# A change to a kernel

A Trainium2 kernel in Tile for eight cores. Each change is traced through the code before it is run; then its result is given, and at the end why.

## The inputs

From the reference program:

~~~python
kernel_name = 'mk_cond_resid_d4_seqx_r2_4bebe5'
~~~

The reference program's inputs, by name, type and shape, before any split over the cores:

~~~text
x: bfloat16 [32, 128, 2048]
cond_128: bfloat16 [32, 128]
fside_S_0: bfloat16 [128]
L0_cond_W0: bfloat16 [128, 128]
L0_cond_b0: bfloat16 [128]
L0_cond_W1: bfloat16 [128, 128]
L0_cond_b1: bfloat16 [128]
L0_cond_W2: bfloat16 [128, 8]
L0_cond_b2: bfloat16 [8]
L0_cond_weight: bfloat16 [8, 128, 128, 1]
L0_cond_bias_k: bfloat16 [8, 128]
L1_cond_weight: bfloat16 [128, 32, 9]
L1_cond_c_weight: bfloat16 [128, 128]
L2_cond_W0: bfloat16 [128, 128]
L2_cond_b0: bfloat16 [128]
L2_cond_W1: bfloat16 [128, 128]
L2_cond_b1: bfloat16 [128]
L2_cond_W2: bfloat16 [128, 8]
L2_cond_b2: bfloat16 [8]
L2_cond_weight: bfloat16 [8, 128, 128, 1]
L2_cond_bias_k: bfloat16 [8, 128]
L3_cond_W0: bfloat16 [128, 128]
L3_cond_b0: bfloat16 [128]
L3_cond_W1: bfloat16 [128, 128]
L3_cond_b1: bfloat16 [128]
L3_cond_W2: bfloat16 [128, 8]
L3_cond_b2: bfloat16 [8]
L3_cond_weight: bfloat16 [8, 128, 128, 1]
L3_cond_bias_k: bfloat16 [8, 128]
~~~

## The kernel

This version passes the check below.

~~~python
from contextlib import ExitStack
from concourse import mybir
from concourse.libnrt import PhysicalAddress, get_dma_mask_from_physical, logical_to_physical_core_id
from concourse.masks import make_identity
BF = mybir.dt.bfloat16
F32 = mybir.dt.float32
ACT = mybir.ActivationFunctionType
ALU = mybir.AluOpType
AX = mybir.AxisListType
ET = mybir.EngineType
NB = 4
H = 2048
X0 = 272
X1 = 1040
CH = 2 * [8 * [256]] + [[256, 256, 256, 256, 512, 512], [256, 512, 512, 512, 256]]
STEPS = [(b, sum(c[:j]), n, j == 0, j == len(c) - 1) for b, c in enumerate(CH) for j, n in enumerate(c)]
ROUNDS = [(b, 256 * i, 256) for b in (0, 1) for i in range(8)] + [(2, 0, 256), (2, 256, 256), (2, 512, 256), (2, 768, 256), (2, 1024, 512), (2, 1536, 512)] + [
    (3, 0, 256), (3, 256, 512), (3, 768, 512), (3, 1280, 768)]
SPLIT = 8
NEAR, FAR = 3 * 16, 4 * 8
NETS = {0: "L0", 2: "L2", 3: "L3"}
def input_shard_spec():
    return {
        "x": (("core_a", "core_b", "hbm"), None, None),
        "cond_128": (("core_a", "core_b", "hbm"), None),
    }
def kernel(tc, ins, outs):
    nc = tc.nc
    x, out = ins["x"], outs[0]
    V, S, T, G = nc.vector, nc.scalar, nc.tensor, nc.gpsimd
    with (
        tc.sbuf_pool(name="sbuf", bufs=1) as P,
        tc.sbuf_pool(name="work", bufs=3) as W,
        tc.psum_pool(name="ps", bufs=8) as PS,
        nc.allow_non_contiguous_dma(reason="a transposed 4 x 128 load and columns"),
        ExitStack() as stack,
        tc.manual_schedule(engines={ET.PE, ET.Activation, ET.DVE, ET.Pool, ET.SP}),
    ):
        recv = [P.tile([128, 7, n], BF, name=f"recv{i}") for i, (_, _, n) in enumerate(ROUNDS)]
        mine = [P.tile([128, H], BF, name=f"mine{b}") for b in range(NB)]
        def bank(name, dtype=F32):
            return PS.tile([128, 512 if dtype == F32 else 1024], dtype, name=name, tag="p")
        zero = P.tile([128, 512], BF, name="zero")
        V.memset(zero[:], 0.0)
        ident = P.tile([128, 128], BF, name="ident")
        dummy = P.tile([128, 1], BF, name="dummy")
        onesK = P.tile([128, 128], BF, name="onesK")
        V.memset(onesK[:], 1.0 / 128)
        xt = P.tile([128, NB, H + 2], BF, name="xt")
        V.memset(xt[:, :, 0:1], 0.0)
        V.memset(xt[:, :, H + 1 : H + 2], 0.0)
        Z = P.tile([128, NB, 2, H + 8], BF, name="Z")
        V.memset(Z[:, :, :, 0:4], 0.0)
        V.memset(Z[:, :, :, H + 3 : H + 8], 0.0)
        wd = P.tile([128, 10, 2, 32], BF, name="wd")
        V.memset(wd[:, 9, :, :], 0.0)
        E2 = P.tile([128, NB, 136], BF, name="E2")
        V.memset(E2[:], 0.0)
        bk = {g: P.tile([128, 128], BF, name=f"bk_{g}") for g in NETS}
        for g in NETS:
            V.memset(bk[g][:], 0.0)
        mask16 = P.tile([128, 16], BF, name="mask16")
        mask64 = P.tile([128, 128], BF, name="mask64")
        V.memset(mask64[:, 64:128], 0.0)
        gm = P.tile([128, 2], F32, name="gm")
        def load(eng, name, shape, src):
            t = P.tile(shape, BF, name=name)
            eng.dma_start(out=t[:], in_=src)
            return t
        col = lambda k: ins[k][:].unsqueeze(1)
        wview = lambda n: ins[f"{n}_cond_weight"][:, :, :, :].rearrange("k (h l) i one -> (k h) (l i one)", l=8)
        w0, w1, w2, b0, b1, b2, wt = ({} for _ in range(7))
        def lw0(e, g): w0[g] = load(e, f"w0_{g}", [128, 128], ins[f"{NETS[g]}_cond_W0"][:, :])
        def lw1(e, g): w1[g] = load(e, f"w1_{g}", [128, 128], ins[f"{NETS[g]}_cond_W1"][:, :])
        def lw2(e, g): w2[g] = load(e, f"w2_{g}", [128, 8], ins[f"{NETS[g]}_cond_W2"][:, :])
        def lb0(e, g): b0[g] = load(e, f"b0_{g}", [128, 1], col(f"{NETS[g]}_cond_b0"))
        def lb1(e, g): b1[g] = load(e, f"b1_{g}", [128, 1], col(f"{NETS[g]}_cond_b1"))
        def lb2(e, g): b2[g] = load(e, f"b2_{g}", [128, 8], ins[f"{NETS[g]}_cond_b2"][:].unsqueeze(0).broadcast_to([128, 8]))
        def lwt(e, g): wt[g] = load(e, f"wt_{g}", [128, 1024], wview(NETS[g]))
        def lbk(e, g): e.dma_start(out=bk[g][:].rearrange("(k h) c -> k h c", h=16)[:, 0, :], in_=ins[f"{NETS[g]}_cond_bias_k"][:, :])
        Y = nc.sync
        condT = load(Y, "condT", [128, NB], ins["cond_128"][:, :].rearrange("b d -> d b"))
        S.activation(dummy[:], zero[:, 0:1], ACT.Gelu)
        lw0(Y, 0)
        lw1(Y, 0)
        lw2(Y, 0)
        lb2(Y, 0)
        lw0(Y, 2)
        lw0(Y, 3)
        lwt(Y, 0)
        lw1(Y, 2)
        lw1(Y, 3)
        wn = load(Y, "wn", [128, 288], ins["L1_cond_weight"][:, :, :].rearrange("o i t -> o (i t)"))
        lw2(Y, 2)
        lw2(Y, 3)
        Y.dma_start(out=xt[:, 0, 1 : 1 + X0], in_=x[0][:, 0:X0])
        lwt(Y, 3)
        lwt(Y, 2)
        lbk(Y, 2)
        lbk(Y, 3)
        Y.dma_start(out=xt[:, 0, 1 + X0 : 1 + X1], in_=x[0][:, X0:X1])
        Y.dma_start(out=xt[:, 0, 1 + X1 : 1 + H], in_=x[0][:, X1:H])
        Y.dma_start(out=xt[:, 1, 1 : 1 + H], in_=x[1])
        Y.dma_start(out=xt[:, 2, 1 : 1025], in_=x[2][:, 0:1024])
        lb0(G, 0)
        lb1(G, 0)
        lb0(G, 2)
        lb0(G, 3)
        G.affine_select(out=ident[:], in_=zero[:, 0:128], compare_op=ALU.not_equal, fill=1.0, base=0, pattern=[[-1, 128]],
                        channel_multiplier=1)
        lb1(G, 2)
        lb1(G, 3)
        lb2(G, 2)
        lb2(G, 3)
        lbk(G, 0)
        cwn = load(G, "cwn", [128, 128], ins["L1_cond_c_weight"][:, :])
        fs = load(G, "fs", [128, 1], col("fside_S_0"))
        maskk = P.tile([128, 8], F32, name="maskk")
        with nc.allow_low_precision(reason="sums of one 1 and zeros"):
            V.tensor_reduce(out=maskk[:], in_=ident[:].rearrange("p (k j) -> p k j", j=16), axis=AX.X, op=ALU.add)
            V.tensor_reduce(out=mask16[:], in_=ident[:].rearrange("p (k j) -> p j k", j=16), axis=AX.X, op=ALU.add)
        cc = stack.enter_context(tc.collective(replica_groups=[list(range(8))], shared_outs=[t[:] for t in recv], sems=len(ROUNDS) + SPLIT))
        w2x, b2x = {}, {}
        def more_masks():
            with nc.allow_low_precision(reason="sums of one 1 and zeros"):
                V.tensor_reduce(out=mask64[:, 0:64], in_=ident[:].rearrange("p (k j) -> p j k", j=64), axis=AX.X, op=ALU.add)
            V.tensor_reduce(out=gm[:], in_=maskk[:].rearrange("p (a g j) -> p g a j", g=2, j=2), axis=AX.XY, op=ALU.add)
        def widen(g):
            widen_w(g)
            widen_b(g)
        def wider(out, src, g, name):
            out[g] = P.tile([128, 128], BF, name=f"{name}{g}")
            V.tensor_copy(out=out[g][:].rearrange("p (k j) -> p k j", j=16), in_=src[g][:].unsqueeze(2).broadcast_to([128, 8, 16]))
        def widen_w(g):
            wider(w2x, w2, g, "w2x")
        def widen_b(g):
            wider(b2x, b2, g, "b2x")
        def fill(k, n=128):
            for _ in range(k):
                T.matmul(junk[:, 0:n], lhsT=zero[:, 0:128], rhs=zero[:, 0:n], start=True, stop=True)
        def mm_h(ps, ws, g, rhs):
            T.matmul(ps, lhsT=ws[g][:], rhs=rhs, start=True, stop=True)
        def mm_lg(lg, g, h2, b0, b1):
            n = b1 - b0
            for b in range(b0, b1):
                T.matmul(lg[:, b - b0, 0:8], lhsT=h2[:, b : b + 1].broadcast_to([128, 128]), rhs=w2[g][:], start=b == b0, stop=False)
            T.matmul(lg[:, :, 8], lhsT=w2x[g][:], rhs=h2[:, b0:b1], start=False, stop=False)
            T.matmul(lg[:, :, 0:8], lhsT=onesK[:], rhs=b2[g][:].unsqueeze(1).broadcast_to([128, n, 8]), start=False, stop=False)
            T.matmul(lg[:, :, 8], lhsT=b2x[g][:], rhs=onesK[:, 0:n], start=False, stop=True)
        rr = {}
        for tag, n in (("0", 4), ("b", 8)):
            rr[tag] = P.tile([128, n, 10], F32, name=f"rr{tag}")
            V.memset(rr[tag][:, :, 8:9], -4.0)
        def soft_sub(lg, n, tag):
            mx = P.tile([128, n], F32, name=f"mx{tag}")
            V.reduce_max(out=mx[:], in_=lg[:, :, 0:8], axis=AX.X)
            th = P.tile([128, n, 9], F32, name=f"th{tag}")
            V.tensor_tensor(out=th[:], in0=lg, in1=mx[:].unsqueeze(2).broadcast_to([128, n, 9]), op=ALU.subtract)
            return th
        def soft_tanh(th):
            S.activation(th[:], th[:], ACT.Tanh, scale=-0.5)
        def plus_1(th):
            V.tensor_scalar(out=th[:], in0=th[:], scalar1=1.0, scalar2=None, op0=ALU.add)
        def spread(dst, tag, u, v):
            n = v - u
            V.scalar_tensor_tensor(out=dst, in0=rr[tag][:, u:v, 9:10].broadcast_to([128, n, 16]), scalar=-0.5,
                                   in1=mask16[:].unsqueeze(1).broadcast_to([128, n, 16]), op0=ALU.add, op1=ALU.mult)
        def soft_sum(rs, part):
            V.reduce_sum(out=rs, in_=part, axis=AX.X)
            V.reciprocal(out=rs, in_=rs)
        rs0 = P.tile([128, NB], F32, name="rs0")
        rsb = P.tile([128, 8], F32, name="rsb")
        view9 = lambda t, n: t[:, 0 : 9 * n].rearrange("p (b k) -> p b k", k=9)
        E2v = E2[:, :, 7:135].rearrange("p b (j e) -> p b j e", e=8)[:, :, :, 0]
        L0 = P.tile([128, NB, 16], BF, name="L0")
        L3 = P.tile([128, NB, 16], BF, name="L3")
        BT = P.tile([128, NB, 128], BF, name="BT")
        c0 = P.tile([128, 2, NB], F32, name="c0")
        cw = P.tile([128, 5, 128], BF, name="cw")
        cwc = P.tile([128, 128], BF, name="cwc")
        cb = P.tile([128, NB], F32, name="cb")
        A2 = P.tile([128, NB, 128], BF, name="A2")
        A3T = P.tile([128, NB, 128], BF, name="A3T")
        MT = P.tile([128, NB, 128], BF, name="MT")
        a2 = P.tile([128, NB], BF, name="a2")
        a3 = P.tile([128, NB], F32, name="a3")
        d = P.tile([128, NB], F32, name="d")
        h1 = {g: P.tile([128, NB], BF, name=f"h1_{g}") for g in NETS}
        h2 = {g: P.tile([128, NB], BF, name=f"h2_{g}") for g in NETS}
        def agg_t(dst, g, rhs):
            for l in range(8):
                T.matmul(dst[..., l], lhsT=wt[g][:, 128 * l : 128 * l + 128], rhs=rhs, start=True, stop=True)
        def agg_n(dst, b):
            for l in range(8):
                T.matmul(dst, lhsT=E2[:, b, 7 - l : 135 - l], rhs=wt[2][:, 128 * l : 128 * l + 128], start=(l == 0), stop=(l == 7))
        def plus_i(dst, src, r):
            V.scalar_tensor_tensor(out=dst, in0=src, scalar=r, in1=ident[:], op0=ALU.mult, op1=ALU.add)
        zps, yps, y1s, ops = {}, {}, {}, {}
        def span(i):
            b, h0, n, first, last = STEPS[i]
            return b, h0, n, 3 if first else h0 + 8, H + 4 if last else h0 + n + 8
        def s1(i):
            if i >= len(STEPS):
                return
            b, h0, n, lo, hi = span(i)
            zp = zps[i] = [bank("zp0"), bank("zp1")]
            for q in range(2):
                for s in range(2):
                    T.matmul(zp[q][64 * s : 64 * s + 64, 0 : hi - lo], lhsT=BT[:, b, 64 * q : 64 * q + 64],
                             rhs=xt[:, b, lo - 3 + s : hi - 3 + s], start=True, stop=True)
        def addb(eng, dst, src, bias):
            if eng is S:
                S.activation(dst, src, ACT.Identity, bias=bias)
            else:
                V.tensor_scalar(out=dst, in0=src, scalar1=bias, scalar2=None, op0=ALU.add)
        def zev(i, engs):
            if i >= len(STEPS):
                return
            b, h0, n, lo, hi = span(i)
            zp = zps[i]
            for q in range(2):
                addb(engs[q], Z[:, b, q, lo:hi], zp[q][:, 0 : hi - lo], c0[:, q, b : b + 1])
            if lo == 3:
                if b == 0:
                    G.memset(Z[0:64, b, :, 3:4], 0.0)
                else:
                    S.activation(Z[0:64, b, :, 3:4], zero[0:64, 0:2].unsqueeze(2), ACT.Copy)
            if hi == H + 4:
                S.activation(Z[64:128, b, :, H + 3 : H + 4], zero[64:128, 0:2].unsqueeze(2), ACT.Copy)
        def conv(i, p0=0, p1=5):
            if i >= len(STEPS):
                return
            b, h0, n, lo, hi = span(i)
            if p0 == 0:
                yps[i] = bank("yp")
            for p in range(p0, p1):
                for q in range(2):
                    T.matmul(yps[i][64 * q : 64 * q + 64, 0:n], lhsT=cw[:, p, 64 * q : 64 * q + 64],
                             rhs=Z[:, b, q, h0 + 2 * p : h0 + 2 * p + n], start=(p == 0), stop=(p == 4))
        def halves(engs, n):
            return [(engs[0], 0, n)] if len(engs) == 1 else [(engs[0], 0, n // 2), (engs[1], n // 2, n)]
        def y1ev(i, engs):
            b, h0, n, lo, hi = span(i)
            y1 = y1s[i] = W.tile([128, 512], BF, name="y1")
            for e, u, v in halves(engs, n):
                addb(e, y1[:, u:v], yps[i][:, u:v], cb[:, b : b + 1])
        def s3(i):
            if i < 0:
                return
            b, h0, n, lo, hi = span(i)
            op = ops[i] = bank("op")
            for q in range(2):
                T.matmul(op[64 * q : 64 * q + 64, 0:n], lhsT=MT[:, b, 64 * q : 64 * q + 64], rhs=y1s[i][:, 0:n], start=True, stop=True)
        def oev(i, engs):
            if i < 0:
                return
            b, h0, n, lo, hi = span(i)
            for e, u, v in halves(engs, n):
                addb(e, mine[b][:, h0 + u : h0 + v], ops[i][:, u:v], d[:, b : b + 1])
        junk = bank("junk")
        fill(5, 512)
        sa, la, sb, sc = bank("sa"), bank("la"), bank("sb"), bank("sc")
        lg0 = view9(la, 4)
        def hidden1(ps, g):
            mm_h(ps[:, 0:4], w0, g, condT[:])
            S.activation(h1[g][:], ps[:, 0:4], ACT.Gelu, bias=b0[g][:])
        def hidden2(ps, g):
            mm_h(ps[:, 4:8], w1, g, h1[g][:])
            S.activation(h2[g][:], ps[:, 4:8], ACT.Gelu, bias=b1[g][:])
        hidden1(sa, 0)
        fill(4)
        hidden2(sa, 0)
        widen(0)
        fill(5)
        mm_lg(lg0, 0, h2[0], 0, 4)
        hidden1(sb, 2)
        fill(3)
        hidden1(sc, 3)
        th0 = soft_sub(lg0, NB, "0")
        soft_tanh(th0)
        more_masks()
        fill(7)
        hidden2(sb, 2)
        fill(4)
        hidden2(sc, 3)
        fill(2)
        plus_1(th0)
        V.reciprocal(out=rr["0"][:, :, 9], in_=th0[:, :, 8])
        V.reciprocal(out=rr["0"][:, :, 0:8], in_=th0[:, :, 0:8])
        spread(L0[:], "0", 0, 4)
        soft_sum(rs0[:], rr["0"][:, :, 0:9])
        ap0 = bank("ap0")
        agg_t(ap0[:].rearrange("p (b h l) -> p b h l", b=NB, l=8), 0, L0[:])
        def make_bt(b):
            plus_i(BT[:, b, :], ap0[:, 128 * b : 128 * b + 128], rs0[:, b : b + 1])
        widen_w(2)
        widen_b(2)
        widen_w(3)
        widen_b(3)
        make_bt(0)
        wn3 = wn[:].rearrange("o (i t) -> o t i", t=9)
        S.activation(wd[:, 0:9, 0, :], wn3, ACT.Copy, scale=gm[:, 0:1])
        S.activation(wd[:, 0:9, 1, :], wn3, ACT.Copy, scale=gm[:, 1:2])
        fill(8)
        lb = bank("lb")
        lgb = view9(lb, 8)
        mm_lg(lgb[:, 0:4, :], 2, h2[2], 0, 4)
        mm_lg(lgb[:, 4:8, :], 3, h2[3], 0, 4)
        thb = soft_sub(lgb, 8, "b")
        soft_tanh(thb)
        tps = [bank("tpa"), bank("tpb")]
        for p in range(5):
            t = tps[p // 3][:, 128 * (p % 3) : 128 * (p % 3) + 128]
            T.matmul(t, lhsT=wd[:, 2 * p : 2 * p + 2, :, :].rearrange("o s g i -> o (s g i)"), rhs=ident[:], start=True, stop=p != 2)
            if p == 2:
                T.matmul(t, lhsT=mask64[:], rhs=ident[:], start=False, stop=True)
        S.activation(cw[:, 0:3, :], tps[0][:, 0:384].rearrange("p (t o) -> p t o", o=128), ACT.Copy)
        S.activation(cw[:, 3:5, :], tps[1][:, 0:256].rearrange("p (t o) -> p t o", o=128), ACT.Copy)
        cpb = sa[:, 16:24].rearrange("p (q b) -> p q b", q=2)
        for q in range(2):
            for s in range(2):
                T.matmul(cpb[64 * s : 64 * s + 64, q, :], lhsT=bk[0][:, 64 * q : 64 * q + 64], rhs=L0[:, :, 0], start=True, stop=True)
        s1(0)
        by_b = lambda t, u, v: t.rearrange("p (g b) k -> p g b k", g=2)[:, :, u:v, :]
        V.tensor_tensor(out=c0[:], in0=cpb, in1=rs0[:].unsqueeze(1).broadcast_to([128, 2, NB]), op=ALU.mult)
        plus_1(thb)
        V.reciprocal(out=rr["b"][:, :, 9], in_=thb[:, :, 8])
        spread(L3[:], "b", 4, 8)
        spread(E2v, "b", 0, 4)
        V.reciprocal(out=by_b(rr["b"][:], 0, 1)[:, :, :, 0:8], in_=by_b(thb[:], 0, 1)[:, :, :, 0:8])
        rsv = rsb[:].rearrange("p (g b) -> p g b", g=2)
        soft_sum(rsv[:, :, 0:1], by_b(rr["b"][:], 0, 1)[:, :, :, 0:9])
        zev(0, (S, S))
        fill(6)
        p3, pa, pc = bank("p3"), bank("pa"), bank("pc")
        agg_t(p3[:].rearrange("p (b h l) -> p b h l", b=NB, l=8), 3, L3[:])
        def make_a3(b):
            plus_i(A3T[:, b, :], p3[:, 128 * b : 128 * b + 128], rsb[:, 4 + b : 5 + b])
        make_a3(0)
        tq = bank("tq", BF)
        T.transpose(tq[:, 0:128], cwn[:], ident[:])
        S.activation(cwc[:], tq[:, 0:128], ACT.Copy)
        agg_n(pa[:, 0:128], 0)
        plus_i(A2[:, 0, :], pa[:, 0:128], rsb[:, 0:1])
        T.matmul(sa[:, 24:28], lhsT=cwc[:], rhs=condT[:], start=True, stop=True)
        S.activation(cb[:], sa[:, 24:28], ACT.Identity, bias=fs[:])
        T.matmul(pc[:, 0:4], lhsT=bk[2][:], rhs=E2[:, :, 7], start=True, stop=True)
        T.matmul(pc[:, 4:8], lhsT=bk[3][:], rhs=L3[:, :, 0], start=True, stop=True)
        V.tensor_tensor(out=a2[:, 0:1], in0=pc[:, 0:1], in1=rsb[:, 0:1], op=ALU.mult)
        V.tensor_tensor(out=a3[:, 0:1], in0=pc[:, 4:5], in1=rsb[:, 4:5], op=ALU.mult)
        make_bt(1)
        s1(1)
        zev(1, (S, S))
        conv(0)
        T.matmul(pa[:, 128:256], lhsT=A2[:, 0, :], rhs=A3T[:, 0, :], start=True, stop=True)
        T.matmul(pc[:, 8:9], lhsT=A3T[:, 0, :], rhs=a2[:, 0:1], start=True, stop=True)
        S.activation(MT[:, 0, :], pa[:, 128:256], ACT.Copy)
        conv(1, 0, 3)
        y1ev(0, (V,))
        V.tensor_tensor(out=d[:, 0:1], in0=pc[:, 8:9], in1=a3[:, 0:1], op=ALU.add)
        s3(0)
        oev(0, (V,))
        conv(1, 3, 5)
        y1ev(1, (S,))
        s1(2)
        zev(2, (S, V))
        bg = {}
        def br_sum():
            V.reciprocal(out=by_b(rr["b"][:], 1, 4)[:, :, :, 0:8], in_=by_b(thb[:], 1, 4)[:, :, :, 0:8])
            V.reduce_sum(out=rsv[:, :, 1:4], in_=by_b(rr["b"][:], 1, 4)[:, :, :, 0:9], axis=AX.X)
            V.reciprocal(out=rsv[:, :, 1:4], in_=rsv[:, :, 1:4])
            V.tensor_tensor(out=a2[:, 1:4], in0=pc[:, 1:4], in1=rsb[:, 1:4], op=ALU.mult)
            V.tensor_tensor(out=a3[:, 1:4], in0=pc[:, 5:8], in1=rsb[:, 5:8], op=ALU.mult)
        def br_a2(b):
            p2 = bg["p2", b] = bank("a2r")
            agg_n(p2[:, 0:128], b)
        def br_a2ev(b):
            plus_i(A2[:, b, :], bg["p2", b][:, 0:128], rsb[:, b : b + 1])
        def br_mt(b):
            p = bg["mt", b] = bank("mtr")
            T.matmul(p[:, 0:128], lhsT=A2[:, b, :], rhs=A3T[:, b, :], start=True, stop=True)
            T.matmul(p[:, 128:129], lhsT=A3T[:, b, :], rhs=a2[:, b : b + 1], start=True, stop=True)
        def br_mtev(b):
            p = bg["mt", b]
            S.activation(MT[:, b, :], p[:, 0:128], ACT.Copy)
            V.tensor_tensor(out=d[:, b : b + 1], in0=p[:, 128:129], in1=a3[:, b : b + 1], op=ALU.add)
        outv = out[:, :, :].rearrange("(r b) p n -> b p r n", b=NB)
        pieces = {3: (2, 1024), 5: (2, 1536), 7: (3, 0), 8: (3, 512), 9: (3, 1024), 10: (3, 1536)}
        def results(rounds, first):
            for arm in tc.SwitchCoreId([ET.Pool, ET.SP], n=512):
                rank = arm.logical % 8
                if rank == 0:
                    if first:
                        nc.sync.dma_start(out=xt[:, 2, 1025 : 1 + H], in_=x[2][:, 1024:H])
                        nc.sync.dma_start(out=xt[:, 3, 1 : 1 + H], in_=x[3])
                        cc.wait_entry_barrier(synchronizes=[recv[0][:]])
                    for b, h0, n in rounds:
                        i = ROUNDS.index((b, h0, n))
                        if i < 2:
                            nc.sync.dma_start(out=out[b][:, h0 : h0 + n], in_=mine[b][:, h0 : h0 + n])
                        parts = [(i, NEAR, 0, 3), (len(ROUNDS) + i, FAR, 3, 7)] if i < SPLIT else [(i, NEAR + FAR, 0, 7)]
                        for k, inc, u, v in parts:
                            cc.wait_inc(cc.sems[k], inc, acquire=[recv[i][:, u:v, :]])
                            nc.sync.dma_start(out=outv[b][:, 1 + u : 1 + v, h0 : h0 + n], in_=recv[i][:, u:v, :])
                        if b > 1 or (h0 + n) % 1024 == 0:
                            m = 512 if i == 3 else 1024 if b < 2 else n
                            nc.sync.dma_start(out=out[b][:, h0 + n - m : h0 + n], in_=mine[b][:, h0 + n - m : h0 + n])
                else:
                    dst = logical_to_physical_core_id(arm.logical - rank, arm.node_id_4 & 1, trn_type="TRN2")
                    mask = get_dma_mask_from_physical(arm.pa.phys, dst)
                    assert bin(mask).count("1") == (16 if rank < 4 else 8), (rank, mask)
                    for b, h0, n in rounds:
                        i = ROUNDS.index((b, h0, n))
                        cc.remote_dma(
                            recv[i][:, rank - 1, :], mine[b][:, h0 : h0 + n],
                            remote_sem=cc.sems[len(ROUNDS) + i if rank > 3 and i < SPLIT else i],
                            pid=PhysicalAddress.from_phys(dst).pnc, routing_id=arm.pa.rid, dma_engine_mask=mask,
                        )
                        if i in pieces:
                            xb, u = pieces[i]
                            nc.gpsimd.dma_start(out=xt[:, xb, 1 + u : 513 + u], in_=x[xb][:, u : u + 512])
        N = len(STEPS)
        before = {6: [lambda: br_a2(1)], 7: [lambda: br_mt(1)], 10: [lambda: br_a2(2)], 11: [lambda: br_mt(2)],
                  13: [lambda: br_a2(3)], 14: [lambda: br_mt(3)]}
        between = {1: [], 2: [br_sum], 3: [lambda: make_a3(1), lambda: make_a3(2), lambda: make_a3(3)]}
        after = {4: [lambda: make_bt(2)], 5: [lambda: make_bt(3)], 6: [lambda: br_a2ev(1)], 7: [lambda: br_mtev(1)],
                 10: [lambda: br_a2ev(2)], 11: [lambda: br_mtev(2)], 13: [lambda: br_a2ev(3)], 14: [lambda: br_mtev(3)]}
        DEEP = 3
        for i in range(1, N):
            if i == 13:
                results(ROUNDS[:12], True)
            if i > 1:
                conv(i, 3 if i <= DEEP else 0, 5)
                y1ev(i, (S if i < 8 and i % 2 or i == 2 else V,))
            if i > DEEP + 1:
                s3(i - 1)
                oev(i - 1, (V,))
            s1(i + 2)
            zev(i + 2, (S, S))
            for f in before.get(i, ()):
                f()
            if 1 < i < DEEP:
                conv(i + 1, 0, 3)
            if i <= DEEP:
                s3(i)
                if i == 1:
                    conv(2, 0, 3)
                for f in between[i]:
                    f()
                oev(i, (V,))
            for f in after.get(i, ()):
                f()
        s3(N - 1)
        oev(N - 1, (V,))
        results(ROUNDS[12:], False)
~~~

## The check

Each version is built for the chip and then run in the instruction-level simulator with its race detector on. The run must end, and the outputs must be finite and agree with the reference within bounds. A version can fail by a data race, a semaphore race, a deadlock, NaN or inf, wrong values, a read of memory that it has not written, or a refusal by the build. The simulator fills memory that was never written with NaN and refuses most reads of bytes that still belong to an earlier tile. Tile gives a tile its slot at its first write; tiles of one tag take their slots in the order in which the code first writes them, while other ready work may be reordered; a deadlock over slots is found when the kernel is built. The race detector takes semaphore waits and drains, with what follows from them, as order. Queue order serves between TensorE's matmuls and transposes, except in the row-tile case below; on another engine it does not order a compute instruction's write after an earlier compute instruction's read, whatever the distance. It also counts as data races, when nothing orders them, two engines on one PSUM bank and 32-partition quadrant, reads included; two matmuls from different row tiles of one tiling mode into one bank and quadrant; and two Pool instructions in which different Q7 cores both read or both write the same 16 partitions, the cores being counted from each operand's start partition. A wait on an engine's compute instruction covers its earlier compute instructions. Most reads of SBUF or PSUM bytes last written under another tensor's name are refused, padding included.

## Change 1, to the kernel above

~~~diff
--- before.py
+++ after.py
@@ -17,7 +17,6 @@
 ROUNDS = [(b, 256 * i, 256) for b in (0, 1) for i in range(8)] + [(2, 0, 256), (2, 256, 256), (2, 512, 256), (2, 768, 256), (2, 1024, 512), (2, 1536, 512)] + [
     (3, 0, 256), (3, 256, 512), (3, 768, 512), (3, 1280, 768)]
 SPLIT = 8
-NEAR, FAR = 3 * 16, 4 * 8
 NETS = {0: "L0", 2: "L2", 3: "L3"}
 def input_shard_spec():
     return {
@@ -119,7 +118,7 @@
         with nc.allow_low_precision(reason="sums of one 1 and zeros"):
             V.tensor_reduce(out=maskk[:], in_=ident[:].rearrange("p (k j) -> p k j", j=16), axis=AX.X, op=ALU.add)
             V.tensor_reduce(out=mask16[:], in_=ident[:].rearrange("p (k j) -> p j k", j=16), axis=AX.X, op=ALU.add)
-        cc = stack.enter_context(tc.collective(replica_groups=[list(range(8))], shared_outs=[t[:] for t in recv], sems=len(ROUNDS) + SPLIT))
+        cc = stack.enter_context(tc.collective(replica_groups=[list(range(8))], shared_outs=[t[:] for t in recv], sems=7))
         w2x, b2x = {}, {}
         def more_masks():
             with nc.allow_low_precision(reason="sums of one 1 and zeros"):
@@ -398,9 +397,10 @@
                         i = ROUNDS.index((b, h0, n))
                         if i < 2:
                             nc.sync.dma_start(out=out[b][:, h0 : h0 + n], in_=mine[b][:, h0 : h0 + n])
-                        parts = [(i, NEAR, 0, 3), (len(ROUNDS) + i, FAR, 3, 7)] if i < SPLIT else [(i, NEAR + FAR, 0, 7)]
-                        for k, inc, u, v in parts:
-                            cc.wait_inc(cc.sems[k], inc, acquire=[recv[i][:, u:v, :]])
+                        parts = [(0, 3), (3, 7)] if i < SPLIT else [(0, 7)]
+                        for u, v in parts:
+                            for k in range(u, v):
+                                cc.wait_inc(cc.sems[k], 16 if k < 3 else 8, acquire=[recv[i][:, k, :]])
                             nc.sync.dma_start(out=outv[b][:, 1 + u : 1 + v, h0 : h0 + n], in_=recv[i][:, u:v, :])
                         if b > 1 or (h0 + n) % 1024 == 0:
                             m = 512 if i == 3 else 1024 if b < 2 else n
@@ -413,7 +413,7 @@
                         i = ROUNDS.index((b, h0, n))
                         cc.remote_dma(
                             recv[i][:, rank - 1, :], mine[b][:, h0 : h0 + n],
-                            remote_sem=cc.sems[len(ROUNDS) + i if rank > 3 and i < SPLIT else i],
+                            remote_sem=cc.sems[rank - 1],
                             pid=PhysicalAddress.from_phys(dst).pnc, routing_id=arm.pa.rid, dma_engine_mask=mask,
                         )
                         if i in pieces:
~~~

### Trace

1. The diff, hunk by hunk.
- `NEAR, FAR = 3 * 16, 4 * 8` is deleted.
- `tc.collective(... sems=...)` goes from `len(ROUNDS) + SPLIT` to `7`.
- Rank 0's wait loop: `parts` loses its semaphore and count; each sender `k` in `u..v` gets `wait_inc(cc.sems[k], 16 if k < 3 else 8, acquire=[recv[i][:, k, :]])`.
- The sender's `remote_sem` becomes `cc.sems[rank - 1]`.
- No tile, bank, tag or destination slice changes.

2. Names and indices. `NEAR` and `FAR` were read only in the replaced `parts` line, so no name is left dangling. `len(ROUNDS)` = 16 + 6 + 4 = 26, so the old count was 34. New indices: `rank - 1` for ranks 1 to 7 is 0 to 6, and `k` runs over 0..2 and 3..6. All lie inside 7. In bounds.

3. Do the totals balance? The assert keeps 16 mask bits for ranks 1 to 3 and 8 for ranks 4 to 7. Old NEAR = 3 senders × 16 = 48 and FAR = 4 × 8 = 32, which gives 16 and 8 per DMA. Senders k = 0..2 are ranks 1..3 with 16; k = 3..6 are ranks 4..7 with 8. Over 26 rounds, sender 0 posts 416 and rank 0 consumes 26 × 16 = 416; sender 6 posts 208 and 26 × 8 = 208 is consumed. No count starves, so no hang follows from the arithmetic.

4. Are rounds taken in one order on both sides? Both loop over the same `rounds`: `ROUNDS[:12]` at `i == 13`, then `ROUNDS[12:]`. The nth wait on `sems[k]` is meant for the nth DMA of that sender. Round 0 reads `recv[0][:, 0:3, :]` after waits on sems 0, 1, 2, then `3:7` after sems 3 to 6. The slices acquired together cover exactly what each output DMA reads.

5. Can a wait be met by increments other than those of its own DMA? Earlier, `sems[i]` served one round: for i = 0 the wait for 48 was the whole sum of all increments that semaphore would ever receive (ranks 1 to 3, one DMA each), and `sems[26]` likewise 32. For i >= 8 the wait of 80 was again the whole sum. No partial value was ever waited for.

6. Now `sems[0]` receives increments from rank 1's round 0, round 1, round 2, and so on. The first trips on the sender are `cc.remote_dma(recv[0][:, 0, :], mine[0][:, 0:256], remote_sem=cc.sems[0])`, then the same for `recv[1]` and `mine[0][:, 256:512]`. Does anything between them hold the second until the first has landed? The loop contains only the `remote_dma`, and for `i in pieces` an x load (first at i = 3). At `i == 13` the `mine` data for batch 0 is long computed, so there is no useful delay from the source either. No printed wait separates them.

7. Does each DMA raise the count at one instant? The Trainium skill's DMA page says the increment is one +1 per participating engine, posted as that engine's data lands, and that the engines finish independently. With 16 engines, suppose 15 finish round 0 and one of those also finishes round 1 while the sixteenth still writes round 0: `sems[0]` reads 16. Rank 0's first wait is then met by 15 increments of round 0 and one of round 1, and the following `nc.sync.dma_start(... in_=recv[0][:, 0:3, :])` may read unlanded bytes. The same page names this case: two DMAs in flight on one semaphore, remedied there by a semaphore per in-flight slot.

8. Could ring order on each engine close it? Per-engine order only makes engine e post round 0 before round 1; it gives no order between engines. For the far senders the same happens with 8: seven from round 3 plus one from round 4. In a middle trip, round 11 can be met with round 12's increments. Only the last wait, at 416 or 208, is the full sum. The suspicion stands.

9. Does rank 0 pace the senders? Rank 0 sends nothing back between rounds; `wait_entry_barrier` appears once before the first wait. There is no flow control from rank 0, so several DMAs per sender can overlap.

10. Other places: the recv slices stay distinct per round and sender, so no overwrite arises. The output read after a partial arrival is a data race as a consequence, but the ambiguous count is met at the wait itself, before that read. How the detector models engines of one remote DMA is not printed. The forecast is a semaphore race on the per-sender semaphores, from the first rounds on.

Verdict before the run: it fails with a semaphore race (chance of passing: 15 in 100).

### Result

The version failed with a semaphore race.

~~~text
concourse.bass_interp.WorkerRaceCondition: Worker process crashed during simulation: 1 (exit code 1)
Worker 1 raised bass_rust.SemaphoreRace: SP (I-50042) waits for semaphore $101 collective_0_88 >= 16, which can be met by core 1 (I-1001) (incremented it to 16) and also by core 1 (I-16594) (incremented it to 320): on hardware the wait may pass after either.
~~~

## Trying a fix

Steps 6 to 8 found it: rank 0's SP wait for 16 on $101 can be met by core 1's first increment or by its twentieth (320 = 20 × 16). The repair gives each sender one semaphore per `results` call, awaited once for its whole sum; far senders get the same.

~~~diff
--- before.py
+++ after.py
@@ -119,5 +119,5 @@
             V.tensor_reduce(out=maskk[:], in_=ident[:].rearrange("p (k j) -> p k j", j=16), axis=AX.X, op=ALU.add)
             V.tensor_reduce(out=mask16[:], in_=ident[:].rearrange("p (k j) -> p j k", j=16), axis=AX.X, op=ALU.add)
-        cc = stack.enter_context(tc.collective(replica_groups=[list(range(8))], shared_outs=[t[:] for t in recv], sems=7))
+        cc = stack.enter_context(tc.collective(replica_groups=[list(range(8))], shared_outs=[t[:] for t in recv], sems=14))
         w2x, b2x = {}, {}
         def more_masks():
@@ -394,4 +394,7 @@
                         nc.sync.dma_start(out=xt[:, 3, 1 : 1 + H], in_=x[3])
                         cc.wait_entry_barrier(synchronizes=[recv[0][:]])
+                    for k in range(7):
+                        cc.wait_inc(cc.sems[k if first else 7 + k], len(rounds) * (16 if k < 3 else 8),
+                                    acquire=[recv[ROUNDS.index(r)][:, k, :] for r in rounds])
                     for b, h0, n in rounds:
                         i = ROUNDS.index((b, h0, n))
@@ -400,6 +403,4 @@
                         parts = [(0, 3), (3, 7)] if i < SPLIT else [(0, 7)]
                         for u, v in parts:
-                            for k in range(u, v):
-                                cc.wait_inc(cc.sems[k], 16 if k < 3 else 8, acquire=[recv[i][:, k, :]])
                             nc.sync.dma_start(out=outv[b][:, 1 + u : 1 + v, h0 : h0 + n], in_=recv[i][:, u:v, :])
                         if b > 1 or (h0 + n) % 1024 == 0:
@@ -414,5 +415,5 @@
                         cc.remote_dma(
                             recv[i][:, rank - 1, :], mine[b][:, h0 : h0 + n],
-                            remote_sem=cc.sems[rank - 1],
+                            remote_sem=cc.sems[rank - 1 if first else 6 + rank],
                             pid=PhysicalAddress.from_phys(dst).pnc, routing_id=arm.pa.rid, dma_engine_mask=mask,
                         )
~~~

The waits become 192 and 96 for the first 12 rounds, 224 and 112 for the last 14. Each is all that its semaphore ever gains, so no later increment can stand in for a missing one. Senders never wait for rank 0's outputs, so the later waits close no cycle. Fourteen semaphores stay below the original 34. The remaining risk is one `wait_inc` that acquires slices of 12 or 14 tiles, a form not printed elsewhere. Chance of passing: 87 in 100.

The patched version passed the check.

The run confirms that whole-sum waits clear the race and that one `wait_inc` may acquire slices of many tiles; the patched version was not run on a chip. The patch cures the fault but orders more than needed: no sender's slice of round 0 can be read before that sender's 12 rounds have landed. Within a call an output DMA from `recv` can no longer start while a sender whose slice it reads still has rounds of that call to land, and the patch needs 14 semaphores instead of 7.

## Why change 1 failed

A remote increment that a wait did not count is safe only when it is ordered after that wait, or after the increments the wait counted; the detector reports it otherwise. Before the change each semaphore served one round, so every wait was its whole sum.

A chip could be harmed too: the Trainium skill's DMA page reports stale reads on trn2 from such sharing, in one test program. This kernel on a chip: not run.

The trace in hindsight. The forecast was right. Steps 6 and 7 decided it: no wait between sends for the previous one's landing, and a threshold of 16 below the eventual 416.

One false step, 6: "the `mine` data for batch 0 is long computed, so there is no useful delay from the source either". `i == 13` is only a place in the program text. Each send reads a `mine` slice and must follow the `oev` that writes it, so the source does pace the sends. That pacing orders a send's start, not the landing of the previous one, so the finding stands.

Step 10 left open how the detector models the sends; the message names whole increments, to 16 and to 320. The patched version lacks the early read named there.

To carry over. When remote sends are regrouped onto fewer semaphores, check that every increment a wait does not count is ordered after that wait or after the increments it counts; a wait for the whole sum leaves no such increment. Balanced totals alone do not tell one round's arrival from another's.
